# A change to a kernel

A Trainium2 kernel in Tile for eight cores. Each change is traced through the code before it is run; then its result is given, and at the end why.

## The inputs

From the reference program:

~~~python
kernel_name = 'mk_sandwich_d1_jaxref_r8_6a41fa'
~~~

The reference program's inputs, by name, type and shape, before any split over the cores:

~~~text
L0_attn_x: bfloat16 [16, 256, 128]
L0_attn_w_q: bfloat16 [128, 128]
L0_attn_b_q: bfloat16 [128]
L0_attn_w_k: bfloat16 [128, 128]
L0_attn_b_k: bfloat16 [128]
L0_attn_w_v: bfloat16 [128, 128]
L0_attn_b_v: bfloat16 [128]
L0_attn_w_o: bfloat16 [128, 128]
L0_attn_b_o: bfloat16 [128]
L0_ffn_gate_w: bfloat16 [32, 128]
L0_ffn_e_bias: bfloat16 [32]
L0_ffn_up_w: bfloat16 [32, 64, 128]
L0_ffn_down_w: bfloat16 [32, 128, 64]
L0_ffn_shared_up_w: bfloat16 [256, 128]
L0_ffn_shared_down_w: bfloat16 [128, 256]
~~~

## The kernel

This version passes the check below.

~~~python
from concourse import mybir
from concourse.masks import make_identity
AF = mybir.ActivationFunctionType
ALU = mybir.AluOpType
BF = mybir.dt.bfloat16
F32 = mybir.dt.float32
RS8 = 1.0 / (8.0 ** 0.5)
def input_shard_spec():
    return {"L0_attn_x": (("core_a", "core_b", "hbm"), None, None)}
def kernel(tc, ins, outs):
    nc = tc.nc
    out = outs[0]
    with (
        tc.sbuf_pool(name="const", bufs=1) as cp,
        tc.sbuf_pool(name="work", bufs=2) as wp,
        tc.sbuf_pool(name="pts", bufs=4) as pp4,
        tc.psum_pool(name="ps_s", bufs=2) as ps_s,
        tc.psum_pool(name="ps_m", bufs=2) as ps_m,
        tc.psum_pool(name="ps_t", bufs=1) as ps_t,
        tc.psum_pool(name="ps_a", bufs=1) as ps_a,
    ):
        ident = cp.tile([128, 128], BF, name="ident")
        make_identity(nc, ident[:])
        eps = cp.tile([128, 1], F32, name="eps")
        nc.vector.memset(eps[:], 1e-5)
        nc.scalar.preload_act_table_set("natural_log_exp_and_others")
        x = cp.tile([128, 2, 2, 128], BF, name="x")
        nc.sync.dma_start(out=x[:], in_=ins["L0_attn_x"].rearrange("b (p tt) d -> p b tt d", tt=2))
        w4 = cp.tile([128, 4, 128], BF, name="w4")
        nc.scalar.dma_start(out=w4[:, 0, :], in_=ins["L0_attn_w_q"][:, :])
        nc.sync.dma_start(out=w4[:, 1, :], in_=ins["L0_attn_w_k"][:, :])
        brow = cp.tile([1, 2, 128], BF, name="brow")
        bias_pad = cp.tile([1, 2, 128], BF, name="bias_pad")
        nc.scalar.dma_start(out=brow[:, 0, :], in_=ins["L0_attn_b_q"][:].unsqueeze(0))
        nc.sync.dma_start(out=brow[:, 1, :], in_=ins["L0_attn_b_k"][:].unsqueeze(0))
        nc.sync.dma_start(out=w4[:, 2, :], in_=ins["L0_attn_w_v"][:, :])
        nc.gpsimd.dma_start(out=bias_pad[:, 0, :], in_=ins["L0_attn_b_v"][:].unsqueeze(0))
        nc.gpsimd.dma_start(out=bias_pad[:, 1, :], in_=ins["L0_attn_b_o"][:].unsqueeze(0))
        nc.gpsimd.dma_start(out=w4[:, 3, :], in_=ins["L0_attn_w_o"][:, :])
        gate_n = cp.tile([32, 128], BF, name="gate_n")
        nc.gpsimd.dma_start(out=gate_n[:], in_=ins["L0_ffn_gate_w"][:, :])
        ebias = cp.tile([128, 32], BF, name="ebias")
        nc.gpsimd.dma_start(out=ebias[:], in_=ins["L0_ffn_e_bias"][:].partition_broadcast(128))
        sup_n = cp.tile([128, 2, 128], BF, name="sup_n")
        nc.gpsimd.dma_start(out=sup_n[:], in_=ins["L0_ffn_shared_up_w"].rearrange("(c p) d -> p c d", p=128))
        sdn_n = cp.tile([128, 256], BF, name="sdn_n")
        nc.gpsimd.dma_start(out=sdn_n[:], in_=ins["L0_ffn_shared_down_w"][:, :])
        up_n = cp.tile([128, 16, 128], BF, name="up_n")
        dn_n = cp.tile([128, 32, 64], BF, name="dn_n")
        upv = ins["L0_ffn_up_w"].rearrange("(c two) i d -> (two i) c d", two=2)
        dnv = ins["L0_ffn_down_w"].rearrange("e h i -> h e i")
        for k in range(2):
            nc.sync.dma_start(out=up_n[:, 8 * k:8 * k + 8, :], in_=upv[:, 8 * k:8 * k + 8, :])
        for k in range(2):
            nc.sync.dma_start(out=dn_n[:, 16 * k:16 * k + 16, :], in_=dnv[:, 16 * k:16 * k + 16, :])
        onesrow = cp.tile([1, 128], BF, name="onesrow")
        nc.vector.memset(onesrow[:], 1.0)
        mhalf = cp.tile([128, 4], F32, name="mhalf")
        nc.vector.memset(mhalf[:], -0.5)
        WqA = cp.tile([128, 4, 32], BF, name="WqA")
        WqB = cp.tile([128, 4, 32], BF, name="WqB")
        WkA = cp.tile([128, 3, 4, 32], BF, name="WkA")
        WkB = cp.tile([128, 4, 32], BF, name="WkB")
        WvT = cp.tile([128, 128], BF, name="WvT")
        WoT = cp.tile([128, 128], BF, name="WoT")
        for t in (WqA, WqB, WkA, WkB):
            nc.vector.memset(t[:], 0.0)
        brp = cp.tile([1, 6, 4, 32], BF, name="brp")
        nc.vector.memset(brp[:], 0.0)
        for j in range(3):
            nc.vector.memset(brp[:, 2 + j, :, 24 + j:25 + j], 1.0)
        nc.vector.memset(brp[:, 5, :, 8:9], 1.0)
        Va = cp.tile([128, 4, 16, 9], BF, name="Va")
        nc.vector.memset(Va[:, :, :, 8:9], 1.0)
        def rstd_act(mv_var, n, tag):
            l = wp.tile([128, n], F32, name=f"ln_{tag}")
            nc.scalar.activation(out=l[:], in_=mv_var, func=AF.Ln, bias=eps[:], scale=1.0)
            r = wp.tile([128, n], F32, name=f"rs_{tag}")
            nc.scalar.activation(out=r[:], in_=l[:], func=AF.Exp, scale=-0.5)
            return r
        def rstd_pool(mv_var, n, tag):
            ve = wp.tile([128, n], F32, name=f"ve_{tag}")
            nc.vector.tensor_scalar_add(ve[:], mv_var, 1e-5)
            r = wp.tile([128, n], F32, name=f"rs_{tag}")
            nc.gpsimd.tensor_tensor(out=r[:], in0=ve[:], in1=mhalf[:, 0:n], op=ALU.pow)
            return r
        def stats(src_list, tag):
            n = len(src_list)
            mv = wp.tile([128, n, 2], F32, name=f"mv_{tag}")
            for i, s in enumerate(src_list):
                st = wp.tile([128, 6], F32, name=f"st_{tag}")
                nc.vector.bn_stats(out=st[:], in_=s)
                nc.vector.bn_aggr(out=mv[:, i, :], in_=st[:])
            return mv
        def tr_tile():
            return ps_t.tile([128, 8, 128], BF, name="tr")
        xn = cp.tile([128, 4, 128], BF, name="xn")
        xnT = [cp.tile([128, 256], BF, name=f"xnT{b}") for b in range(2)]
        def ln1(b):
            mv = stats([x[:, b, i, :] for i in range(2)], f"l1{b}")
            rstd = rstd_act(mv[:, :, 1], 2, f"l1{b}")
            for i in range(2):
                nc.vector.tensor_scalar(out=xn[:, 2 * b + i, :], in0=x[:, b, i, :], scalar1=mv[:, i, 0:1],
                                        scalar2=rstd[:, i:i + 1], op0=ALU.subtract, op1=ALU.mult)
        def ln1_t(b):
            xt = tr_tile()
            for i in range(2):
                nc.tensor.transpose(xt[:, i, :], xn[:, 2 * b + i, :], ident[:])
            nc.vector.tensor_copy(out=xnT[b][:], in_=xt[:, 0:2, :].rearrange("d i p -> d (i p)"))
        ln1(0)
        nc.vector.tensor_copy(out=brp[:, 0, :, 0:24], in_=brow[:, 0, 0:96].rearrange("o (g y) -> o g y", g=4))
        nc.vector.tensor_copy(out=brp[:, 1, :, 0:8], in_=brow[:, 0, 96:128].rearrange("o (g y) -> o g y", g=4))
        for j in range(3):
            nc.vector.tensor_copy(
                out=brp[:, 2 + j, :, 8 * j:8 * j + 8],
                in_=brow[:, 1, 0:96].rearrange("o (g j y) -> o g j y", g=4, j=3)[:, :, j, :])
        nc.vector.tensor_copy(out=brp[:, 5, :, 0:8], in_=brow[:, 1, 96:128].rearrange("o (g y) -> o g y", g=4))
        wt = ps_m.tile([128, 8, 128], BF, name="mm")
        for i in range(2):
            nc.tensor.transpose(wt[:, i, :], w4[:, i, :], ident[:])
        nc.scalar.activation(out=WqA[:, :, 0:24], in_=wt[:, 0, 0:96].rearrange("d (g y) -> d g y", g=4), func=AF.Copy)
        nc.scalar.activation(out=WqB[:, :, 0:8], in_=wt[:, 0, 96:128].rearrange("d (g y) -> d g y", g=4), func=AF.Copy)
        for j in range(3):
            nc.vector.tensor_copy(
                out=WkA[:, j, :, 8 * j:8 * j + 8],
                in_=wt[:, 1, 0:96].rearrange("d (g j y) -> d g j y", g=4, j=3)[:, :, j, :])
        nc.vector.tensor_copy(out=WkB[:, :, 0:8], in_=wt[:, 1, 96:128].rearrange("d (g y) -> d g y", g=4))
        bc_ps = ps_t.tile([128, 32], F32, name="tr")
        for i in range(6):
            nc.tensor.matmul(out=bc_ps[:, i:i + 1], lhsT=brp[:, i, :, :].rearrange("o g y -> o (g y)"),
                             rhs=onesrow[:, 0:1], start=True, stop=True)
        bcol = cp.tile([128, 6], F32, name="bcol")
        nc.vector.tensor_copy(out=bcol[:], in_=bc_ps[:, 0:6])
        ln1_t(0)
        QK = [[cp.tile([128, 256], BF, name=f"QK{i}_{b}") for i in range(6)] for b in range(2)]
        Wl = (WqA[:], WqB[:], WkA[:, 0], WkA[:, 1], WkA[:, 2], WkB[:])
        def proj(b, engines):
            for n, (i, e) in enumerate(zip((0, 2, 3, 4, 1, 5), engines)):
                pp = (ps_m if n % 2 else ps_t).tile([128, 256], F32, name="mm" if n % 2 else "tr")
                nc.tensor.matmul(out=pp[:], lhsT=Wl[i].rearrange("d g y -> d (g y)"), rhs=xnT[b][:], start=True, stop=True)
                if e == "v":
                    nc.vector.tensor_scalar_add(QK[b][i][:], pp[:], bcol[:, i:i + 1])
                else:
                    nc.scalar.activation(out=QK[b][i][:], in_=pp[:], func=AF.Identity, bias=bcol[:, i:i + 1], scale=1.0)
        def vproj(b):
            vp = ps_m.tile([128, 2, 128], F32, name="mm")
            for i in range(2):
                nc.tensor.matmul(out=vp[:, i, :], lhsT=onesrow[:], rhs=bias_pad[:, 0, :], start=True, stop=False)
                nc.tensor.matmul(out=vp[:, i, :], lhsT=xnT[b][:, 128 * i:128 * i + 128], rhs=WvT[:], start=False, stop=True)
            nc.vector.tensor_copy(out=Va[:, 2 * b:2 * b + 2, :, 0:8], in_=vp[:].rearrange("p i (h y) -> p i h y", h=16))
        def hidx(r, slot):
            return 3 * r + slot if slot < 3 else 12 + r
        o_tiles = {}
        def scores(u):
            b = u // 2
            Qs = (QK[b][0], QK[b][0], QK[b][0], QK[b][1])
            Ks = (QK[b][2], QK[b][3], QK[b][4], QK[b][5])
            pts = []
            for hf in range(2):
                for rp in range(2):
                    sp = ps_s.tile([128, 2, 2, 2, 128], F32, name="sc")
                    for st in range(2):
                        for si in range(2):
                            for ri in range(2):
                                r, slot = 2 * rp + ri, 2 * hf + si
                                nc.tensor.matmul(out=sp[:, ri, si, st, :], lhsT=Ks[slot][32 * r:32 * r + 32, 128 * st:128 * st + 128],
                                                 rhs=Qs[slot][32 * r:32 * r + 32, 128 * (u % 2):128 * (u % 2) + 128], start=True, stop=True)
                    pt = pp4.tile([128, 2, 2, 2, 128], BF, name="pt")
                    nc.scalar.activation(out=pt[:], in_=sp[:], func=AF.Exp, scale=RS8)
                    pts.append((hf, rp, pt))
            return pts
        def av(u, pts):
            b = u // 2
            o_ps = ps_a.tile([128, 16, 9], F32, name="o")
            for hf, rp, pt in pts:
                for ri in range(2):
                    for si in range(2):
                        h = hidx(2 * rp + ri, 2 * hf + si)
                        for st in range(2):
                            nc.tensor.matmul(out=o_ps[:, h, :], lhsT=pt[:, ri, si, st, :], rhs=Va[:, 2 * b + st, h, :],
                                             start=(st == 0), stop=(st == 1))
            return o_ps
        mine = cp.tile([128, 4, 128], BF, name="mine")
        def post(u, o_ps):
            rstd_f = rstd_act if u == 3 else rstd_pool
            rec = wp.tile([128, 16], F32, name="rec")
            nc.vector.reciprocal(rec[:], o_ps[:, :, 8])
            ob = wp.tile([128, 16, 8], BF, name="ob")
            nc.vector.tensor_tensor(out=ob[:], in0=o_ps[:, :, 0:8], in1=rec[:].unsqueeze(2).to_broadcast([128, 16, 8]), op=ALU.mult)
            ot = ps_t.tile([128, 128], BF, name="tr")
            nc.tensor.transpose(ot[:], ob[:].rearrange("p h y -> p (h y)"), ident[:])
            oT = wp.tile([128, 128], BF, name="oT")
            nc.vector.tensor_copy(out=oT[:], in_=ot[:])
            y = ps_t.tile([128, 128], F32, name="tr")
            nc.tensor.matmul(out=y[:], lhsT=onesrow[:], rhs=bias_pad[:, 1, :], start=True, stop=False)
            nc.tensor.matmul(out=y[:], lhsT=oT[:], rhs=WoT[:], start=False, stop=True)
            mv = stats([y[:]], "l2")
            rstd = rstd_f(mv[:, :, 1], 1, "l2")
            w = wp.tile([128, 128], F32, name="w")
            nc.vector.scalar_tensor_tensor(out=w[:], in0=y[:], scalar=rstd[:], in1=x[:, u // 2, u % 2, :], op0=ALU.mult, op1=ALU.add)
            sh = wp.tile([128, 1], F32, name="sh")
            nc.gpsimd.tensor_tensor(out=sh[:], in0=mv[:, :, 0], in1=rstd[:], op=ALU.mult)
            return w, sh
        def ffn(u, w, sh):
            rstd_f = rstd_act if u == 3 else rstd_pool
            mv = stats([w[:]], "l3")
            rstd = rstd_f(mv[:, :, 1], 1, "l3")
            hb = wp.tile([128, 128], BF, name="hb")
            nc.vector.tensor_scalar(out=hb[:], in0=w[:], scalar1=mv[:, 0, 0:1], scalar2=rstd[:], op0=ALU.subtract, op1=ALU.mult)
            ht = ps_t.tile([128, 128], BF, name="tr")
            nc.tensor.transpose(ht[:], hb[:], ident[:])
            hT = wp.tile([128, 128], BF, name="hT")
            nc.vector.tensor_copy(out=hT[:], in_=ht[:])
            lg = ps_t.tile([128, 32], F32, name="tr")
            nc.tensor.matmul(out=lg[:], lhsT=hT[:], rhs=gateT[:], start=True, stop=True)
            ab = wp.tile([128, 32], F32, name="ab")
            nc.scalar.activation(out=ab[:], in_=lg[:], func=AF.Abs)
            ea = wp.tile([128, 32], F32, name="ea")
            nc.scalar.activation(out=ea[:], in_=ab[:], func=AF.Exp, scale=-1.0)
            l0 = wp.tile([128, 32], F32, name="l0")
            nc.scalar.activation(out=l0[:], in_=ea[:], func=AF.Ln, bias=1.0, scale=1.0)
            nl = wp.tile([128, 32], F32, name="nl")
            nc.vector.scalar_tensor_tensor(out=nl[:], in0=lg[:], scalar=0.0, in1=l0[:], op0=ALU.min, op1=ALU.subtract)
            ss = wp.tile([128, 32], F32, name="ss")
            nc.scalar.activation(out=ss[:], in_=nl[:], func=AF.Exp, scale=0.5)
            sg = wp.tile([128, 32], F32, name="sg")
            nc.vector.tensor_tensor(out=sg[:], in0=ss[:], in1=ss[:], op=ALU.mult)
            sc = wp.tile([128, 8, 4], F32, name="scb")
            nc.vector.tensor_tensor(out=sc[:].rearrange("p g k -> p (g k)"), in0=sg[:], in1=ebias[:], op=ALU.add)
            mx = wp.tile([128, 8, 2], F32, name="mx")
            nc.vector.tensor_tensor(out=mx[:], in0=sc[:, :, 0:2], in1=sc[:, :, 2:4], op=ALU.max)
            g3 = wp.tile([128, 8, 3], F32, name="g3")
            nc.vector.tensor_tensor(out=g3[:, :, 1:3], in0=sc[:, :, 0:2], in1=sc[:, :, 2:4], op=ALU.add)
            nc.vector.tensor_tensor(out=g3[:, :, 0], in0=mx[:, :, 0], in1=mx[:, :, 1], op=ALU.add)
            gs = wp.tile([128, 8], F32, name="gs")
            nc.vector.tensor_reduce(out=gs[:], in_=g3[:], axis=mybir.AxisListType.X, op=ALU.max)
            g8 = wp.tile([128, 8], F32, name="g8")
            nc.vector.max(out=g8[:], in_=gs[:])
            mk = wp.tile([128, 32], F32, name="mk")
            nc.vector.scalar_tensor_tensor(out=mk[:].rearrange("p (g k) -> p g k", g=8),
                                           in0=gs[:].unsqueeze(2).to_broadcast([128, 8, 4]), scalar=g8[:, 3:4],
                                           in1=sc[:], op0=ALU.is_ge, op1=ALU.mult)
            t8 = wp.tile([128, 8], F32, name="t8")
            nc.vector.max(out=t8[:], in_=mk[:])
            sC = wp.tile([128, 32], F32, name="sC")
            nc.vector.scalar_tensor_tensor(out=sC[:], in0=mk[:], scalar=t8[:, 5:6], in1=ss[:], op0=ALU.is_ge, op1=ALU.mult)
            shp = ps_m.tile([128, 2, 128], F32, name="mm")
            for c in range(2):
                nc.tensor.matmul(out=shp[:, c, :], lhsT=supT[:, c, :], rhs=hT[:], start=True, stop=True)
            shr = wp.tile([128, 2, 128], BF, name="shr")
            nc.scalar.activation(out=shr[:], in_=shp[:], func=AF.Relu)
            shH = wp.tile([128, 2, 128], BF, name="shH")
            nc.gpsimd.tensor_tensor(out=shH[:], in0=shr[:], in1=shr[:], op=ALU.mult)
            g = wp.tile([128, 4, 512], BF, name="g")
            HT = wp.tile([128, 16, 128], BF, name="HT")
            for k in range(4):
                hp = ps_m.tile([128, 8, 64], F32, name="mm")
                nc.tensor.matmul(out=hp[:].rearrange("p e i -> p (e i)"), lhsT=hT[:],
                                 rhs=upT[:, 4 * k:4 * k + 4, :].rearrange("d c i -> d (c i)"), start=True, stop=True)
                nc.vector.scalar_tensor_tensor(out=g[:, k, :].rearrange("p (e i) -> p e i", e=8), in0=hp[:], scalar=0.0,
                                               in1=sC[:, 8 * k:8 * k + 8].unsqueeze(2).to_broadcast([128, 8, 64]),
                                               op0=ALU.max, op1=ALU.mult)
            wsel = wp.tile([128, 32], F32, name="wsel")
            ws = wp.tile([128, 1], F32, name="ws")
            nc.vector.scalar_tensor_tensor(out=wsel[:], in0=sC[:], scalar=1.0, in1=sC[:], op0=ALU.mult, op1=ALU.mult, accum_out=ws[:])
            wse = wp.tile([128, 1], F32, name="wse")
            nc.vector.tensor_scalar(out=wse[:], in0=ws[:], scalar1=1e-20, scalar2=0.4, op0=ALU.add, op1=ALU.mult)
            rw = wp.tile([128, 1], F32, name="rw")
            nc.vector.reciprocal(rw[:], wse[:])
            for k in range(2):
                t = tr_tile() if k == 0 else ps_m.tile([128, 8, 128], BF, name="mm")
                for c in range(8):
                    cc = 8 * k + c
                    nc.tensor.transpose(t[:, c, :], g[:, cc // 4, 128 * (cc % 4):128 * (cc % 4) + 128], ident[:])
                nc.scalar.activation(out=HT[:, 8 * k:8 * k + 8, :], in_=t[:], func=AF.Square)
            fs = ps_m.tile([128, 128], F32, name="mm")
            for c in range(2):
                nc.tensor.matmul(out=fs[:], lhsT=shH[:, c, :], rhs=sdnT[:, c, :], start=(c == 0), stop=(c == 1))
            fsb = wp.tile([128, 128], F32, name="fsb")
            nc.scalar.activation(out=fsb[:], in_=fs[:], func=AF.Copy)
            f = ps_m.tile([128, 128], F32, name="mm")
            for c in range(16):
                nc.tensor.matmul(out=f[:], lhsT=HT[:, c, :], rhs=dnT[:, c, :], start=(c == 0), stop=(c == 15))
            ft = wp.tile([128, 128], F32, name="ft")
            nc.vector.scalar_tensor_tensor(out=ft[:], in0=f[:], scalar=rw[:], in1=fsb[:], op0=ALU.mult, op1=ALU.add)
            x1 = wp.tile([128, 128], F32, name="x1")
            nc.vector.tensor_scalar(out=x1[:], in0=w[:], scalar1=sh[:], scalar2=None, op0=ALU.subtract)
            mv = stats([ft[:]], "l4")
            rstd = rstd_f(mv[:, :, 1], 1, "l4")
            z = wp.tile([128, 128], F32, name="z4")
            nc.vector.tensor_scalar(out=z[:], in0=ft[:], scalar1=mv[:, 0, 0:1], scalar2=rstd[:], op0=ALU.subtract, op1=ALU.mult)
            nc.vector.tensor_tensor(out=mine[:, u, :], in0=z[:], in1=x1[:], op=ALU.add)
        proj(0, "vavava")
        p0 = scores(0)
        wt2 = tr_tile()
        nc.tensor.transpose(wt2[:, 0, :], w4[:, 2, :], ident[:])
        nc.vector.tensor_copy(out=WvT[:], in_=wt2[:, 0, :])
        vproj(0)
        o0 = av(0, p0)
        ln1(1)
        ln1_t(1)
        proj(1, "vvvvvv")
        vproj(1)
        wt2 = tr_tile()
        nc.tensor.transpose(wt2[:, 0, :], w4[:, 3, :], ident[:])
        nc.vector.tensor_copy(out=WoT[:], in_=wt2[:, 0, :])
        upT = cp.tile([128, 16, 128], BF, name="upT")
        dnT = cp.tile([128, 16, 128], BF, name="dnT")
        supT = cp.tile([128, 2, 128], BF, name="supT")
        sdnT = cp.tile([128, 2, 128], BF, name="sdnT")
        gateT = cp.tile([128, 32], BF, name="gateT")
        t = tr_tile()
        for c in range(2):
            nc.tensor.transpose(t[:, c, :], sup_n[:, c, :], ident[:])
            nc.tensor.transpose(t[:, 2 + c, :], sdn_n[:, 128 * c:128 * c + 128], ident[:])
        nc.tensor.transpose(t[:, 4, 0:32], gate_n[:], ident[0:32, 0:32])
        nc.vector.tensor_copy(out=gateT[:], in_=t[:, 4, 0:32])
        nc.vector.tensor_copy(out=supT[:], in_=t[:, 0:2, :])
        nc.vector.tensor_copy(out=sdnT[:], in_=t[:, 2:4, :])
        for src, dst in ((up_n[:], upT), (dn_n[:].rearrange("h (c two) i -> h c (two i)", two=2), dnT)):
            for k in range(2):
                t = tr_tile()
                for c in range(8):
                    nc.tensor.transpose(t[:, c, :], src[:, 8 * k + c, :], ident[:])
                nc.vector.tensor_copy(out=dst[:, 8 * k:8 * k + 8, :], in_=t[:])
        w = post(0, o0)
        for u in range(4):
            ffn(u, *w)
            if u < 3:
                w = post(u + 1, av(u + 1, scores(u + 1)))
        every = cp.tile([128, 8, 512], BF, name="every")
        with tc.collective(replica_groups=[list(range(8))], shared_outs=[every[:]], sems=1) as cc:
            (recv,) = cc.sems
            inc = cc.remote_dma_broadcast_einops(every[:], mine[:].rearrange("p u d -> p (u d)"), remote_sem=recv, repeat="R p f -> S p R f")
            cc.wait_inc(recv, inc, acquire=[every[:]])
        for b in range(2):
            (nc.sync if b else nc.scalar).dma_start(out=out.rearrange("(r b) (p tt) d -> b p r (tt d)", b=2, tt=2)[b],
                              in_=every[:, :, 256 * b:256 * b + 256])
~~~

## The check

Each version is built for the chip and then run in the instruction-level simulator with its race detector on. The run must end, and the outputs must be finite and agree with the reference within bounds. A version can fail by a data race, a semaphore race, a deadlock, NaN or inf, wrong values, a read of memory that it has not written, or a refusal by the build. The simulator fills memory that was never written with NaN and refuses most reads of bytes that still belong to an earlier tile. Tile gives a tile its slot at its first write; tiles of one tag take their slots in the order in which the code first writes them, while other ready work may be reordered; a deadlock over slots is found when the kernel is built.

## Change 1, to the kernel above

~~~diff
--- before.py
+++ after.py
@@ -1,3 +1,4 @@
+import heapq
 from concourse import mybir
 from concourse.masks import make_identity
 AF = mybir.ActivationFunctionType
@@ -15,8 +16,7 @@
         tc.sbuf_pool(name="work", bufs=2) as wp,
         tc.sbuf_pool(name="pts", bufs=4) as pp4,
         tc.psum_pool(name="ps_s", bufs=2) as ps_s,
-        tc.psum_pool(name="ps_m", bufs=2) as ps_m,
-        tc.psum_pool(name="ps_t", bufs=1) as ps_t,
+        tc.psum_pool(name="ps_m", bufs=3) as ps_m,
         tc.psum_pool(name="ps_a", bufs=1) as ps_a,
     ):
         ident = cp.tile([128, 128], BF, name="ident")
@@ -80,7 +80,7 @@
             return r
         def rstd_pool(mv_var, n, tag):
             ve = wp.tile([128, n], F32, name=f"ve_{tag}")
-            nc.vector.tensor_scalar_add(ve[:], mv_var, 1e-5)
+            nc.gpsimd.tensor_scalar_add(ve[:], mv_var, 1e-5)
             r = wp.tile([128, n], F32, name=f"rs_{tag}")
             nc.gpsimd.tensor_tensor(out=r[:], in0=ve[:], in1=mhalf[:, 0:n], op=ALU.pow)
             return r
@@ -93,7 +93,7 @@
                 nc.vector.bn_aggr(out=mv[:, i, :], in_=st[:])
             return mv
         def tr_tile():
-            return ps_t.tile([128, 8, 128], BF, name="tr")
+            return ps_m.tile([128, 8, 128], BF, name="mm")
         xn = cp.tile([128, 4, 128], BF, name="xn")
         xnT = [cp.tile([128, 256], BF, name=f"xnT{b}") for b in range(2)]
         def ln1(b):
@@ -125,7 +125,7 @@
                 out=WkA[:, j, :, 8 * j:8 * j + 8],
                 in_=wt[:, 1, 0:96].rearrange("d (g j y) -> d g j y", g=4, j=3)[:, :, j, :])
         nc.vector.tensor_copy(out=WkB[:, :, 0:8], in_=wt[:, 1, 96:128].rearrange("d (g y) -> d g y", g=4))
-        bc_ps = ps_t.tile([128, 32], F32, name="tr")
+        bc_ps = ps_m.tile([128, 32], F32, name="mm")
         for i in range(6):
             nc.tensor.matmul(out=bc_ps[:, i:i + 1], lhsT=brp[:, i, :, :].rearrange("o g y -> o (g y)"),
                              rhs=onesrow[:, 0:1], start=True, stop=True)
@@ -136,12 +136,13 @@
         Wl = (WqA[:], WqB[:], WkA[:, 0], WkA[:, 1], WkA[:, 2], WkB[:])
         def proj(b, engines):
             for n, (i, e) in enumerate(zip((0, 2, 3, 4, 1, 5), engines)):
-                pp = (ps_m if n % 2 else ps_t).tile([128, 256], F32, name="mm" if n % 2 else "tr")
+                pp = ps_m.tile([128, 256], F32, name="mm")
                 nc.tensor.matmul(out=pp[:], lhsT=Wl[i].rearrange("d g y -> d (g y)"), rhs=xnT[b][:], start=True, stop=True)
                 if e == "v":
                     nc.vector.tensor_scalar_add(QK[b][i][:], pp[:], bcol[:, i:i + 1])
                 else:
                     nc.scalar.activation(out=QK[b][i][:], in_=pp[:], func=AF.Identity, bias=bcol[:, i:i + 1], scale=1.0)
+                yield
         def vproj(b):
             vp = ps_m.tile([128, 2, 128], F32, name="mm")
             for i in range(2):
@@ -150,12 +151,21 @@
             nc.vector.tensor_copy(out=Va[:, 2 * b:2 * b + 2, :, 0:8], in_=vp[:].rearrange("p i (h y) -> p i h y", h=16))
         def hidx(r, slot):
             return 3 * r + slot if slot < 3 else 12 + r
-        o_tiles = {}
-        def scores(u):
+        out_o = {}
+        def attention(u):
             b = u // 2
             Qs = (QK[b][0], QK[b][0], QK[b][0], QK[b][1])
             Ks = (QK[b][2], QK[b][3], QK[b][4], QK[b][5])
-            pts = []
+            o_ps = ps_a.tile([128, 16, 9], F32, name="o")
+            out_o[u] = o_ps
+            pend = None
+            def av(hf, rp, pt):
+                for ri in range(2):
+                    for si in range(2):
+                        h = hidx(2 * rp + ri, 2 * hf + si)
+                        for st in range(2):
+                            nc.tensor.matmul(out=o_ps[:, h, :], lhsT=pt[:, ri, si, st, :], rhs=Va[:, 2 * b + st, h, :],
+                                             start=(st == 0), stop=(st == 1))
             for hf in range(2):
                 for rp in range(2):
                     sp = ps_s.tile([128, 2, 2, 2, 128], F32, name="sc")
@@ -167,90 +177,115 @@
                                                  rhs=Qs[slot][32 * r:32 * r + 32, 128 * (u % 2):128 * (u % 2) + 128], start=True, stop=True)
                     pt = pp4.tile([128, 2, 2, 2, 128], BF, name="pt")
                     nc.scalar.activation(out=pt[:], in_=sp[:], func=AF.Exp, scale=RS8)
-                    pts.append((hf, rp, pt))
-            return pts
-        def av(u, pts):
-            b = u // 2
-            o_ps = ps_a.tile([128, 16, 9], F32, name="o")
-            for hf, rp, pt in pts:
-                for ri in range(2):
-                    for si in range(2):
-                        h = hidx(2 * rp + ri, 2 * hf + si)
-                        for st in range(2):
-                            nc.tensor.matmul(out=o_ps[:, h, :], lhsT=pt[:, ri, si, st, :], rhs=Va[:, 2 * b + st, h, :],
-                                             start=(st == 0), stop=(st == 1))
-            return o_ps
+                    if pend:
+                        av(*pend)
+                    pend = (hf, rp, pt)
+                    yield 1.0
+            yield 0.9
+            av(*pend)
         mine = cp.tile([128, 4, 128], BF, name="mine")
-        def post(u, o_ps):
-            rstd_f = rstd_act if u == 3 else rstd_pool
+        def chain(u):
+            o_ps = out_o[u]
+            rstd_f = rstd_act if u >= 2 else rstd_pool
             rec = wp.tile([128, 16], F32, name="rec")
             nc.vector.reciprocal(rec[:], o_ps[:, :, 8])
+            yield 0.2
             ob = wp.tile([128, 16, 8], BF, name="ob")
             nc.vector.tensor_tensor(out=ob[:], in0=o_ps[:, :, 0:8], in1=rec[:].unsqueeze(2).to_broadcast([128, 16, 8]), op=ALU.mult)
-            ot = ps_t.tile([128, 128], BF, name="tr")
+            yield 0.2
+            ot = ps_m.tile([128, 128], BF, name="mm")
             nc.tensor.transpose(ot[:], ob[:].rearrange("p h y -> p (h y)"), ident[:])
+            yield 0.2
             oT = wp.tile([128, 128], BF, name="oT")
             nc.vector.tensor_copy(out=oT[:], in_=ot[:])
-            y = ps_t.tile([128, 128], F32, name="tr")
+            yield 0.2
+            y = ps_m.tile([128, 128], F32, name="mm")
             nc.tensor.matmul(out=y[:], lhsT=onesrow[:], rhs=bias_pad[:, 1, :], start=True, stop=False)
+            yield 0.2
             nc.tensor.matmul(out=y[:], lhsT=oT[:], rhs=WoT[:], start=False, stop=True)
+            yield 0.2
             mv = stats([y[:]], "l2")
+            yield 0.2
             rstd = rstd_f(mv[:, :, 1], 1, "l2")
+            yield 0.2
             w = wp.tile([128, 128], F32, name="w")
             nc.vector.scalar_tensor_tensor(out=w[:], in0=y[:], scalar=rstd[:], in1=x[:, u // 2, u % 2, :], op0=ALU.mult, op1=ALU.add)
+            yield 0.2
             sh = wp.tile([128, 1], F32, name="sh")
             nc.gpsimd.tensor_tensor(out=sh[:], in0=mv[:, :, 0], in1=rstd[:], op=ALU.mult)
-            return w, sh
-        def ffn(u, w, sh):
-            rstd_f = rstd_act if u == 3 else rstd_pool
+            yield 0.2
             mv = stats([w[:]], "l3")
+            yield 0.2
             rstd = rstd_f(mv[:, :, 1], 1, "l3")
+            yield 0.2
             hb = wp.tile([128, 128], BF, name="hb")
             nc.vector.tensor_scalar(out=hb[:], in0=w[:], scalar1=mv[:, 0, 0:1], scalar2=rstd[:], op0=ALU.subtract, op1=ALU.mult)
-            ht = ps_t.tile([128, 128], BF, name="tr")
+            yield 0.2
+            ht = ps_m.tile([128, 128], BF, name="mm")
             nc.tensor.transpose(ht[:], hb[:], ident[:])
+            yield 0.2
             hT = wp.tile([128, 128], BF, name="hT")
             nc.vector.tensor_copy(out=hT[:], in_=ht[:])
-            lg = ps_t.tile([128, 32], F32, name="tr")
+            yield 0.2
+            lg = ps_m.tile([128, 32], F32, name="mm")
             nc.tensor.matmul(out=lg[:], lhsT=hT[:], rhs=gateT[:], start=True, stop=True)
+            yield 0.2
             ab = wp.tile([128, 32], F32, name="ab")
             nc.scalar.activation(out=ab[:], in_=lg[:], func=AF.Abs)
+            yield 0.2
             ea = wp.tile([128, 32], F32, name="ea")
             nc.scalar.activation(out=ea[:], in_=ab[:], func=AF.Exp, scale=-1.0)
+            yield 0.2
             l0 = wp.tile([128, 32], F32, name="l0")
             nc.scalar.activation(out=l0[:], in_=ea[:], func=AF.Ln, bias=1.0, scale=1.0)
+            yield 0.2
             nl = wp.tile([128, 32], F32, name="nl")
             nc.vector.scalar_tensor_tensor(out=nl[:], in0=lg[:], scalar=0.0, in1=l0[:], op0=ALU.min, op1=ALU.subtract)
+            yield 0.2
             ss = wp.tile([128, 32], F32, name="ss")
             nc.scalar.activation(out=ss[:], in_=nl[:], func=AF.Exp, scale=0.5)
+            yield 0.2
             sg = wp.tile([128, 32], F32, name="sg")
             nc.vector.tensor_tensor(out=sg[:], in0=ss[:], in1=ss[:], op=ALU.mult)
+            yield 0.2
             sc = wp.tile([128, 8, 4], F32, name="scb")
             nc.vector.tensor_tensor(out=sc[:].rearrange("p g k -> p (g k)"), in0=sg[:], in1=ebias[:], op=ALU.add)
+            yield 0.2
             mx = wp.tile([128, 8, 2], F32, name="mx")
             nc.vector.tensor_tensor(out=mx[:], in0=sc[:, :, 0:2], in1=sc[:, :, 2:4], op=ALU.max)
+            yield 0.2
             g3 = wp.tile([128, 8, 3], F32, name="g3")
             nc.vector.tensor_tensor(out=g3[:, :, 1:3], in0=sc[:, :, 0:2], in1=sc[:, :, 2:4], op=ALU.add)
+            yield 0.2
             nc.vector.tensor_tensor(out=g3[:, :, 0], in0=mx[:, :, 0], in1=mx[:, :, 1], op=ALU.add)
+            yield 0.2
             gs = wp.tile([128, 8], F32, name="gs")
             nc.vector.tensor_reduce(out=gs[:], in_=g3[:], axis=mybir.AxisListType.X, op=ALU.max)
+            yield 0.2
             g8 = wp.tile([128, 8], F32, name="g8")
             nc.vector.max(out=g8[:], in_=gs[:])
+            yield 0.2
             mk = wp.tile([128, 32], F32, name="mk")
             nc.vector.scalar_tensor_tensor(out=mk[:].rearrange("p (g k) -> p g k", g=8),
                                            in0=gs[:].unsqueeze(2).to_broadcast([128, 8, 4]), scalar=g8[:, 3:4],
                                            in1=sc[:], op0=ALU.is_ge, op1=ALU.mult)
+            yield 0.2
             t8 = wp.tile([128, 8], F32, name="t8")
             nc.vector.max(out=t8[:], in_=mk[:])
+            yield 0.2
             sC = wp.tile([128, 32], F32, name="sC")
             nc.vector.scalar_tensor_tensor(out=sC[:], in0=mk[:], scalar=t8[:, 5:6], in1=ss[:], op0=ALU.is_ge, op1=ALU.mult)
+            yield 0.2
             shp = ps_m.tile([128, 2, 128], F32, name="mm")
             for c in range(2):
                 nc.tensor.matmul(out=shp[:, c, :], lhsT=supT[:, c, :], rhs=hT[:], start=True, stop=True)
+            yield 0.2
             shr = wp.tile([128, 2, 128], BF, name="shr")
             nc.scalar.activation(out=shr[:], in_=shp[:], func=AF.Relu)
+            yield 0.2
             shH = wp.tile([128, 2, 128], BF, name="shH")
             nc.gpsimd.tensor_tensor(out=shH[:], in0=shr[:], in1=shr[:], op=ALU.mult)
+            yield 0.2
             g = wp.tile([128, 4, 512], BF, name="g")
             HT = wp.tile([128, 16, 128], BF, name="HT")
             for k in range(4):
@@ -260,74 +295,105 @@
                 nc.vector.scalar_tensor_tensor(out=g[:, k, :].rearrange("p (e i) -> p e i", e=8), in0=hp[:], scalar=0.0,
                                                in1=sC[:, 8 * k:8 * k + 8].unsqueeze(2).to_broadcast([128, 8, 64]),
                                                op0=ALU.max, op1=ALU.mult)
+                yield 0.5
+            yield 0.2
             wsel = wp.tile([128, 32], F32, name="wsel")
             ws = wp.tile([128, 1], F32, name="ws")
             nc.vector.scalar_tensor_tensor(out=wsel[:], in0=sC[:], scalar=1.0, in1=sC[:], op0=ALU.mult, op1=ALU.mult, accum_out=ws[:])
+            yield 0.2
             wse = wp.tile([128, 1], F32, name="wse")
             nc.vector.tensor_scalar(out=wse[:], in0=ws[:], scalar1=1e-20, scalar2=0.4, op0=ALU.add, op1=ALU.mult)
+            yield 0.2
             rw = wp.tile([128, 1], F32, name="rw")
             nc.vector.reciprocal(rw[:], wse[:])
+            yield 0.2
             for k in range(2):
-                t = tr_tile() if k == 0 else ps_m.tile([128, 8, 128], BF, name="mm")
+                t = tr_tile()
                 for c in range(8):
                     cc = 8 * k + c
                     nc.tensor.transpose(t[:, c, :], g[:, cc // 4, 128 * (cc % 4):128 * (cc % 4) + 128], ident[:])
                 nc.scalar.activation(out=HT[:, 8 * k:8 * k + 8, :], in_=t[:], func=AF.Square)
+                yield 0.5
+            yield 0.2
             fs = ps_m.tile([128, 128], F32, name="mm")
             for c in range(2):
                 nc.tensor.matmul(out=fs[:], lhsT=shH[:, c, :], rhs=sdnT[:, c, :], start=(c == 0), stop=(c == 1))
+            yield 0.2
             fsb = wp.tile([128, 128], F32, name="fsb")
             nc.scalar.activation(out=fsb[:], in_=fs[:], func=AF.Copy)
+            yield 0.2
             f = ps_m.tile([128, 128], F32, name="mm")
             for c in range(16):
                 nc.tensor.matmul(out=f[:], lhsT=HT[:, c, :], rhs=dnT[:, c, :], start=(c == 0), stop=(c == 15))
+            yield 0.2
             ft = wp.tile([128, 128], F32, name="ft")
             nc.vector.scalar_tensor_tensor(out=ft[:], in0=f[:], scalar=rw[:], in1=fsb[:], op0=ALU.mult, op1=ALU.add)
+            yield 0.2
             x1 = wp.tile([128, 128], F32, name="x1")
             nc.vector.tensor_scalar(out=x1[:], in0=w[:], scalar1=sh[:], scalar2=None, op0=ALU.subtract)
+            yield 0.2
             mv = stats([ft[:]], "l4")
+            yield 0.2
             rstd = rstd_f(mv[:, :, 1], 1, "l4")
+            yield 0.2
             z = wp.tile([128, 128], F32, name="z4")
             nc.vector.tensor_scalar(out=z[:], in0=ft[:], scalar1=mv[:, 0, 0:1], scalar2=rstd[:], op0=ALU.subtract, op1=ALU.mult)
+            yield 0.2
             nc.vector.tensor_tensor(out=mine[:, u, :], in0=z[:], in1=x1[:], op=ALU.add)
-        proj(0, "vavava")
-        p0 = scores(0)
-        wt2 = tr_tile()
-        nc.tensor.transpose(wt2[:, 0, :], w4[:, 2, :], ident[:])
-        nc.vector.tensor_copy(out=WvT[:], in_=wt2[:, 0, :])
-        vproj(0)
-        o0 = av(0, p0)
-        ln1(1)
-        ln1_t(1)
-        proj(1, "vvvvvv")
-        vproj(1)
-        wt2 = tr_tile()
-        nc.tensor.transpose(wt2[:, 0, :], w4[:, 3, :], ident[:])
-        nc.vector.tensor_copy(out=WoT[:], in_=wt2[:, 0, :])
         upT = cp.tile([128, 16, 128], BF, name="upT")
         dnT = cp.tile([128, 16, 128], BF, name="dnT")
         supT = cp.tile([128, 2, 128], BF, name="supT")
         sdnT = cp.tile([128, 2, 128], BF, name="sdnT")
         gateT = cp.tile([128, 32], BF, name="gateT")
-        t = tr_tile()
-        for c in range(2):
-            nc.tensor.transpose(t[:, c, :], sup_n[:, c, :], ident[:])
-            nc.tensor.transpose(t[:, 2 + c, :], sdn_n[:, 128 * c:128 * c + 128], ident[:])
-        nc.tensor.transpose(t[:, 4, 0:32], gate_n[:], ident[0:32, 0:32])
-        nc.vector.tensor_copy(out=gateT[:], in_=t[:, 4, 0:32])
-        nc.vector.tensor_copy(out=supT[:], in_=t[:, 0:2, :])
-        nc.vector.tensor_copy(out=sdnT[:], in_=t[:, 2:4, :])
-        for src, dst in ((up_n[:], upT), (dn_n[:].rearrange("h (c two) i -> h c (two i)", two=2), dnT)):
-            for k in range(2):
-                t = tr_tile()
-                for c in range(8):
-                    nc.tensor.transpose(t[:, c, :], src[:, 8 * k + c, :], ident[:])
-                nc.vector.tensor_copy(out=dst[:, 8 * k:8 * k + 8, :], in_=t[:])
-        w = post(0, o0)
-        for u in range(4):
-            ffn(u, *w)
-            if u < 3:
-                w = post(u + 1, av(u + 1, scores(u + 1)))
+        def weights_a():
+            wt2 = tr_tile()
+            nc.tensor.transpose(wt2[:, 0, :], w4[:, 2, :], ident[:])
+            nc.vector.tensor_copy(out=WvT[:], in_=wt2[:, 0, :])
+            yield 0.3
+            vproj(0)
+            yield 0.6
+            ln1(1)
+            yield 0.6
+            ln1_t(1)
+            yield 0.6
+            for _ in proj(1, "vvvvvv"):
+                yield 0.4
+            vproj(1)
+            yield 0.4
+        def weights_b():
+            wt2 = tr_tile()
+            nc.tensor.transpose(wt2[:, 0, :], w4[:, 3, :], ident[:])
+            nc.vector.tensor_copy(out=WoT[:], in_=wt2[:, 0, :])
+            yield 0.3
+            t = tr_tile()
+            for c in range(2):
+                nc.tensor.transpose(t[:, c, :], sup_n[:, c, :], ident[:])
+                nc.tensor.transpose(t[:, 2 + c, :], sdn_n[:, 128 * c:128 * c + 128], ident[:])
+            nc.tensor.transpose(t[:, 4, 0:32], gate_n[:], ident[0:32, 0:32])
+            nc.vector.tensor_copy(out=gateT[:], in_=t[:, 4, 0:32])
+            nc.vector.tensor_copy(out=supT[:], in_=t[:, 0:2, :])
+            nc.vector.tensor_copy(out=sdnT[:], in_=t[:, 2:4, :])
+            yield 1.0
+            for src, dst in ((up_n[:], upT), (dn_n[:].rearrange("h (c two) i -> h c (two i)", two=2), dnT)):
+                for k in range(2):
+                    t = tr_tile()
+                    for c in range(8):
+                        nc.tensor.transpose(t[:, c, :], src[:, 8 * k + c, :], ident[:])
+                    nc.vector.tensor_copy(out=dst[:, 8 * k:8 * k + 8, :], in_=t[:])
+                    yield 1.5
+        def units(u):
+            yield from attention(u)
+            yield 0.5
+            yield from chain(u)
+        for _ in proj(0, "vavava"):
+            pass
+        heap = [(0.0, 0, weights_a()), (2.5, 1, weights_b())] + [(4.0 * u, 2 + u, units(u)) for u in range(4)]
+        heapq.heapify(heap)
+        while heap:
+            t_, n_, g_ = heapq.heappop(heap)
+            dt = next(g_, None)
+            if dt is not None:
+                heapq.heappush(heap, (t_ + dt, n_, g_))
         every = cp.tile([128, 8, 512], BF, name="every")
         with tc.collective(replica_groups=[list(range(8))], shared_outs=[every[:]], sems=1) as cc:
             (recv,) = cc.sems
~~~

### Trace

1. The diff, hunk by hunk.
 - `import heapq` is added.
 - `ps_m` goes to `bufs=3`, and `ps_t` is removed.
 - `rstd_pool` adds 1e-5 with `nc.gpsimd.tensor_scalar_add`.
 - `tr_tile`, `bc_ps`, every `pp` in `proj`, and `ot`, `y`, `ht`, `lg`, `t` now use `ps_m` tag `mm`. `proj` becomes a generator.
 - `scores` and `av` become the generator `attention(u)`. It creates `o_ps` at its start, publishes it in `out_o[u]`, and delays each `av` by one `pt`.
 - `post` and `ffn` become `chain(u)`, with yields. `rstd_f` is `rstd_act` for `u >= 2`.
 - The weight transposes move into `weights_a` and `weights_b`, and a heap interleaves six generators.

2. PSUM space. `sp` has 2·2·2·128 fp32 = 4096 bytes, two banks, and two buffers make 4 banks. `mm` is at most 8·128·2 = 2048 bytes, one bank, and three make 3. `o` is 16·9·4 = 576 bytes, padded to 1 bank. The total is 8 banks, as it was with 4+2+1+1. The space fits exactly.

3. The new Pool operand. Does `nc.gpsimd.tensor_scalar_add(ve[:], mv_var, 1e-5)` touch PSUM? `mv` and `ve` are `wp` tiles in SBUF, fp32, 128 partitions from 0. The Trainium skill (PSUM page) forbids GpSimd only PSUM operands. The `pow` that follows reads the same partitions the same core wrote, and Tile adds the semaphores. This is legal.

4. Heap mechanics. Entries are `(time, n, generator)` with distinct n, and each n has at most one entry, so generators are never compared. `proj` yields None, but it is driven by `for _ in proj(0, "vavava")` and, in `weights_a`, by a loop that yields 0.4. No None stops a heap entry early. Each generator's locals (`t`, `w`, `sc`, `f`) are its own, and `units(u)` binds u as an argument.

5. Writer before reader, in traced time.
 - `weights_a`: `WvT` 0.0, `vproj(0)` 0.3, `ln1(1)` 0.9, `ln1_t(1)` 1.5, the six `proj(1)` trips 2.1 to 4.1, `vproj(1)` about 4.5.
 - `weights_b`: `WoT` 2.5, `gateT`/`supT`/`sdnT` 2.8, `upT` halves 3.8 and 5.3, `dnT` halves 6.8 and 8.3.
 - Unit 0: scores at 0, 1, 2, 3, first `av` at 1.0, last `av` at 4.9, chain from 5.4.
 `Va` for b=0 at 0.3 precedes the av at 1.0. `WoT` at 2.5 precedes its use at 6.4. `gateT` precedes `lg` at 8.4. `upT` ends at 5.3, before `hp` at 12.2. `dnT` ends at 8.3, before `f` at 16.6. Unit 2 starts at 8.0 and needs `QK[1]`, done by 4.1, and `Va` of b=1, done by 4.5. Every read has a writer traced earlier.

6. The `o` slot: `ps_a` has one buffer. Unit 1 first writes its `o_ps` at 5.0, while unit 0's `rec` and `ob` read at 5.4 and 5.6. Can that lock? The slot goes to `o` of unit 1 only when all accessors of `o` of unit 0 are done. Those are the av matmuls up to 4.9, then `rec` and `ob`. They need only matmuls traced before 5.0 and free `wp` slots, and nothing of unit 1. Vector work traced between, such as the `upT` copy at 5.3, does not have to go first, because ready work may be reordered. So unit 1's av waits and no cycle forms. Units 2 (9.0 against 9.4, 9.6) and 3 (13.0 against 13.4, 13.6) repeat this.

7. `sc` and `pt`. Unit 1's four `pt` tiles need unit 0's four freed by its av calls, which do not wait on unit 1. Unit 2's wait on unit 1's av, which waits on `ob` of unit 0. All edges go back to older units. `sp` is freed by its Exp, which needs a `pt` slot: again backwards.

8. Long-lived `wp` tiles, two buffers each. Unit 0's `w` is written at 7.0 and last read by `x1`. From 5.4, 34 steps of 0.2 reach `hp` at 12.2; four of 0.5 and one of 0.2 give `wsel` 14.4, `t` at 15.0 and 15.5, `fs` 16.2, `f` 16.6, `ft` 16.8, `x1` 17.0. Unit 2's `w` is first written at 15.0, before the trace of `x1` of unit 0. Does `x1` of unit 0 depend on anything behind unit 2's `w`? `nc.vector.tensor_scalar(out=x1[:], in0=w[:], scalar1=sh[:], ...)` needs only `w` and `sh` of unit 0 and a fresh `x1` slot. It is ready long before and can be taken while `w` of unit 2 waits. Unit 3 against unit 1 is the same, with the second `x1` slot. `sh` is the same case, at 15.2 against 17.0.

9. Other `wp` tags across a lag of 8.0. `hT` lives 8.2 to 13.7, `sC` 11.4 to 14.4, `shH` 12.0 to 16.2, `g` 12.2 to 15.5, `HT` 15.0 to 16.6. Each spans less than 8.0, so its last access is traced before unit 2 writes that tag. The shared `rs_l2`, `mv_l2` and their like span under one unit of time.

10. `mm` with three slots and up to three chains. Can holders all need a later `mm` tile? `ot` is freed by `oT`. `y` is freed by `w`, needing `oT` from the older `ot`, and for unit 2 also `x1` of unit 0, which uses no `mm` tile. `lg` is freed by `nl`, through ScalarE tiles in SBUF. `hp` is freed by `g`, `t` by `HT`, `fs` by `fsb`, `f` by `ft` with `HT` and `rw`. The inputs come from `mm` tiles traced earlier. Weight tiles wait only on loads. No holder waits for a younger `mm` tile.

11. Accumulation. The `y` group now has a yield between its `start=True` and `start=False` matmuls, so other groups may run between. The Trainium skill (PSUM page) says `first_mm` clears one bank's bits. Each `mm` tile has its own bank, so no foreign start falls in `y`'s bank. The two matmuls of each `o` head stay adjacent. Score row tiles still go to one bank per `ri`.

12. ScalarE functions. `rstd_act` for u=2 uses Ln and Exp, already used by unit 3 and `l0`. Values stay close to the `pow` form.

13. Weighing. All four `mine` columns are written before the heap empties, and the exchange is unaltered. The riskiest new access is unit 2's first write of `w` traced before unit 0's `x1` read, and `o` of unit 1 before `ob` of unit 0. Both close because the late reader depends on old tiles only. The remaining risk is a slot deadlock in the scheduler, but the printed lines give no cycle. The forecast is a pass.

Verdict before the run: it passes the check (chance of passing: 83 in 100).

### Result

The version passed the check.

## Why change 1 passed

A near version read memory that it had not written, or went out of bounds:

~~~text
concourse.bass_interp.WorkerFailure: Worker process crashed during simulation: 1 (exit code 1), 2 (exit code 1), 3 (exit code 1), 4 (exit code 1), 5 (exit code 1), 6 (exit code 1), 7 (exit code 1), 8 (exit code 1)
Worker 1 raised RuntimeError: Attempt to read data for sbuf tensor Va_167 (id: 27) accessed memory that's partially uninitialized
(The other workers' errors are in this exception's `raised`, and on stderr.)
~~~

From that version to this one:

~~~diff
--- before.py
+++ after.py
@@ -388,5 +388,5 @@
         for _ in proj(0, "vavava"):
             pass
-        heap = [(1.0, 0, weights_a()), (6.0, 1, weights_b())] + [(4.0 * u, 2 + u, units(u)) for u in range(4)]
+        heap = [(0.0, 0, weights_a()), (2.5, 1, weights_b())] + [(4.0 * u, 2 + u, units(u)) for u in range(4)]
         heapq.heapify(heap)
         while heap:
~~~

The easiest place to break was `Va`. The trace order fixed by the heap decides which write a read depends on. The first `av` runs in `attention(0)` when unit 0 is resumed at 1.0, and it reads `rhs=Va[:, 2 * b + st, h, :]`, all nine columns. Before that only the memset of `Va[:, :, :, 8:9]` is certain; columns 0:8 come from `vproj(0)`.

The line `heap = [(0.0, 0, weights_a()), (2.5, 1, weights_b())] + ...` starts `weights_a` at 0.0, so `WvT` is traced at 0.0 and `vproj(0)` at 0.3, before 1.0.

The near version started it at `(1.0, 0, weights_a())`. By the heap's tie-break `WvT` comes first at 1.0, then unit 0 at 1.0 with its first `av`, and `vproj(0)` only at 1.3. The matmuls thus read columns 0:8 with no earlier writer, while column 8 was written. The message names `Va_167` as "partially uninitialized", which agrees. The matmul itself is likely, as the message names no instruction.

The rule, from the code and the message: a read needs its writer traced before it. The other shifted weights would still precede their readers in the near version: `WoT` at 6.0 before 6.4, and the last `dnT` half at 11.8 before 16.6 (not run separately).

On a chip. No chip run of this version is shown, and a pass in the simulator leaves that open.

The trace in hindsight. The forecast was right. Step 5 decided it: "`Va` for b=0 at 0.3 precedes the av at 1.0" is exactly the order that the near version lost, with 1.3 against 1.0. Recounted and agreeing: 8 PSUM banks, `dnT` halves at 6.8 and 8.3, 34 steps from 5.4 to 12.2, `w` of unit 2 at 15.0 against `x1` of unit 0 at 17.0. Steps 6 and 8 rested on the scheduler taking ready work ahead of a stalled first write; the pass settles for this build that no slot deadlock arises over `o`, `w` or `sh`. Step 13 named the slots of `w` and `o`, not `Va`, as the riskiest access.

To carry over. When straight-line kernel code is turned into generators merged by start times, compute the traced time of the full write of each part of a tile that is read and of that part's first read, ties included; here a margin of 0.7 on `Va` for b=0 became minus 0.3 with a start one unit later.
